# A change to a kernel

A Trainium2 kernel in raw Bass. Each change is traced through the code before it is run; then its result is given, and at the end why.

## The inputs

The reference program's inputs, by name, type and shape:

~~~text
L0_attn_a_x: float32 [8, 512, 256]
L0_attn_a_w_attn: float32 [768, 256]
L0_attn_a_b_attn: float32 [768]
L0_attn_a_w_proj: float32 [256, 256]
L0_attn_a_b_proj: float32 [256]
L0_attn_a_w_assign: float32 [64, 256]
L0_attn_b_w_qkv: float32 [256, 768]
L0_attn_b_w_proj: float32 [256, 256]
L0_ffn_router_w: float32 [8, 256]
L0_ffn_router_b: float32 [8]
L0_ffn_expert_w: float32 [8, 256, 256]
L0_ffn_expert_b: float32 [8, 256]
~~~

## The kernel

This version passes the check below. Parts that the changes do not touch are left out, as marked.

~~~python
import concourse.bass as bass
from concourse import mybir
from contextlib import ExitStack
fp32 = mybir.dt.float32
bf16 = mybir.dt.bfloat16
ALU = mybir.AluOpType
ACT = mybir.ActivationFunctionType
AX = mybir.AxisListType
P = 128
B, T, C = 8, 512, 256
H, HD = 16, 16
NT = T // P
# ... lines 13 to 16 left out
        for ahead, item in step:
# ... lines 18 to 22 left out
        for par in range(2):
# ... lines 24 to 30 left out
class Uses:
# ... lines 32 to 34 left out
    def at(self, name):
        i = self.names.index(name)
        return i % len(self.banks), i // len(self.banks)
    def claim(self, pe, n, name):
        b, k = self.at(name)
        pe.wait_ge(self.empty[b], n * self.per[b] + (k + 1))
        return self.banks[b]
    def filled(self, ins, name):
        ins.then_inc(self.full[self.at(name)[0]], 1)
    def filled_bank(self, eng, n, name):
        b, k = self.at(name)
        eng.wait_ge(self.full[b], n * self.per[b] + (k + 1))
        return self.banks[b]
    def emptied(self, ins, name):
        ins.then_inc(self.empty[self.at(name)[0]], 1)
    def brought_out(self, eng, n, names, claimed=None):
        for b in range(len(self.banks)):
            ks = [self.at(x)[1] for x in names if self.at(x)[0] == b]
            if ks and (claimed is None or self.at(claimed)[0] != b):
                eng.wait_ge(self.empty[b], n * self.per[b] + (max(ks) + 2))
# ... lines 55 to 60 left out
def ln_rstd(nc, dve, stats, mean, rstd, scr, s_var, s_sqrt):
    me, mo = stats[:, :, 1], stats[:, :, 4]
    half, dif, var, std = (scr[:, i, :] for i in range(4))
# ... lines 64 to 66 left out
    tt(out=var, in0=stats[:, :, 2], in1=stats[:, :, 5], op=ALU.add).then_inc(s_var, 1)
    dve.wait_ge(s_var, 3)
    nc.vector.tensor_scalar(mean[:], half, 0.5, None, ALU.mult).then_inc(s_var, 1)
    nc.vector.tensor_scalar(var, var, 1.0 / C, EPS, ALU.mult, ALU.add).then_inc(s_var, 1)
    nc.vector.tensor_scalar(dif, dif, 0.5, None, ALU.mult).then_inc(s_var, 1)
    dve.wait_ge(s_var, 6)
    tt(out=half, in0=dif, in1=dif, op=ALU.mult).then_inc(s_var, 1)
    dve.wait_ge(s_var, 7)
    tt(out=var, in0=var, in1=half, op=ALU.add).then_inc(s_var, 1)
    dve.wait_ge(s_sqrt, 1)
    nc.vector.reciprocal(rstd[:], std).then_inc(s_var, 1)
    dve.wait_ge(s_var, 9)
    tt(out=half, in0=rstd[:], in1=rstd[:], op=ALU.mult).then_inc(s_var, 1)
    dve.wait_ge(s_var, 10)
    tt(out=half, in0=half, in1=var, op=ALU.mult).then_inc(s_var, 1)
    dve.wait_ge(s_var, 11)
    nc.vector.tensor_scalar(half, half, -0.5, 1.5, ALU.mult, ALU.add).then_inc(s_var, 1)
    dve.wait_ge(s_var, 12)
    tt(out=rstd[:], in0=rstd[:], in1=half, op=ALU.mult).then_inc(s_var, 1)
# ... lines 86 to 89 left out
def cluster_attention(nc, X, stats, ident, w, s_x, more_loads):
    with ExitStack() as ctx:
        sb = lambda name, shape, dt=fp32: ctx.enter_context(nc.sbuf_tensor("a_" + name, shape, dt))
        sem = lambda name: ctx.enter_context(nc.semaphore("a_" + name))
# ... lines 94 to 96 left out
        HQ = 4
        UNITS = NT * (H // HQ)
        DV = HD + 1
        HH = 2
        H8 = H // HH
# ... lines 102 to 117 left out
        xn = sb("xn", [P, NT, C])
# ... lines 119 to 129 left out
        qT = sb("qT", [P, 2, HH, T])
        kT = sb("kT", [P, HH, T])
# ... lines 132 to 134 left out
        V = [sb(f"V{e}", [P, 2, NT, H, DV]) for e in range(2)]
# ... lines 136 to 142 left out
        S, TB, O, PB, MB = bank[0:2], bank[2:4], bank[4], bank[5:7], bank[7]
        PREP = ["xn", "lg", "xT0", "xT1", "lgT", "q0", "lexp", "k0", "k1", "lsum", "wT", "q1", "xb", "v0", "xbT",
# ... lines 145 to 163 left out
        s_zero = sem("zeroed")
# ... lines 165 to 190 left out
        def _(sp):
# ... lines 192 to 201 left out
            for dst, src in loads:
                sp.dma_start(dst, src).then_inc(s_const, 16)
            more_loads(sp)
            sp.wait_ge(s_zero, 2)
# ... lines 206 to 217 left out
        def _(pool):
            nc.gpsimd.memset(bdK[:], 0.0).then_inc(s_zero, 1)
            for e in range(2):
                last = nc.gpsimd.memset(V[e][:], 1.0)
            last.then_inc(s_zero, 1)
            pool.wait_ge(s_zero, 2)
            pool.wait_ge(s_const, LOADS)
            def body(item, n, par):
                if item == "xn":
                    pool.wait_ge(s_xn, (n + 1) * NT)
                    xb = X[:, bass.ds(n * NT, NT), :]
                    nc.gpsimd.tensor_tensor(out=xb, in0=xb, in1=bp[:].unsqueeze(1).broadcast_to([P, NT, C]),
                                            op=ALU.add).then_inc(s_bias, 1)
# ... lines 231 to 243 left out
        def _(dve):
# ... lines 245 to 248 left out
            dve.wait_ge(s_zero, 2)
            def body(item, n, par):
                if item == "xn":
                    for t in range(NT):
                        tt = n * NT + t
                        V_.tensor_scalar(xn[:, t, :], X[:, bass.ds(tt, 1), :], mean[:, bass.ds(tt, 1)],
                                         rstd[:, bass.ds(tt, 1)], ALU.subtract, ALU.mult).then_inc(s_xn, 1)
                elif item == "lg":
                    for t in range(NT):
                        dve.wait_ge(s_xn, n * NT + (t + 1))
                        V_.tensor_tensor_reduce(
                            out=dump[:], in0=xn[:, t, :], in1=wassign[:, t, :], scale=1.0, scalar=0.0,
                            op0=ALU.mult, op1=ALU.add, accum_out=logit[:, t:t + 1]).then_inc(s_logit, 1)
# ... lines 262 to 269 left out
                elif item == "lsum":
                    ex = lexp[:].rearrange("t (c j) -> t c j", j=8)
                    dve.wait_ge(s_lexp, n + 1)
                    V_.tensor_reduce(out=lsum[:], in_=ex, axis=AX.X, op=ALU.add).then_inc(s_lsum, 1)
                    dve.wait_ge(s_lsum, n * 3 + 2)
                    V_.reciprocal(lmax[:], lsum[:]).then_inc(s_lsum, 1)
# ... lines 276 to 284 left out
                elif item in ("q0", "q1"):
                    hh = int(item[1])
# ... lines 287 to 291 left out
                elif item in ("k0", "k1"):
                    hh = int(item[1])
# ... lines 294 to 327 left out
                elif item.startswith("norm"):
# ... lines 329 to 332 left out
                    V_.reciprocal(rsum[:, t % 2, :], o[:, :, HD:DV]).then_inc(s_rsum, 1)
                    dve.wait_ge(s_rsum, n * NT + (t + 1))
                    V_.tensor_tensor(
                        out=y[:, t % 2, :].rearrange("p (h d) -> p h d", h=H), in0=o[:, :, 0:HD],
                        in1=rsum[:, t % 2, :].unsqueeze(2).broadcast_to([P, H, HD]), op=ALU.mult).then_inc(s_y, 1)
# ... lines 338 to 349 left out
        def _(act):
            ln_sqrt(nc, act, scr, s_var, s_sqrt)
            def body(item, n, par):
# ... lines 353 to 355 left out
                elif item == "lexp":
                    pre.brought_out(act, n, ["lgT"])
                    nc.scalar.activation(lexp[:], lrow[:], ACT.Exp).then_inc(s_lexp, 1)
# ... lines 359 to 370 left out
                elif item == "vcl":
                    pre.brought_out(act, n, ["ckv"])
                    for e, r in ((0, 64), (1, 0)):
                        nc.scalar.activation(
                            V[e][r:r + 64, par, :, :, 0:HD],
                            cvb[r:r + 64, :].rearrange("p (h d) -> p h d", h=H).unsqueeze(1)
                            .broadcast_to([64, NT, H, HD]), ACT.Copy).then_inc(s_vc, 1)
# ... lines 378 to 382 left out
                elif item.startswith("turn"):
# ... lines 384 to 386 left out
                    nc.scalar.activation(pT[:, u % 2], TB[u % 2][:].rearrange("p (h q) -> p h q", h=HQ),
                                         ACT.Copy).then_inc(s_pT, 1)
# ... lines 389 to 394 left out
        def _(pe):
            mm = nc.tensor.matmul
# ... lines 397 to 399 left out
            pe.wait_ge(s_zero, 2)
            def body(item, n, par):
# ... lines 402 to 446 left out
                elif item.startswith("score"):
                    u = int(item[5:])
                    t, hq = u // 4, u % 4
                    hh, h0 = hq // 2, (hq % 2) * HQ
# ... lines 451 to 502 left out
def moe_ffn(nc, X, stats, ident, weights, phase, more_loads, out):
    with ExitStack() as ctx:
        sb = lambda name, shape, dt=fp32: ctx.enter_context(nc.sbuf_tensor(f"f{phase}_" + name, shape, dt))
        sem = lambda name: ctx.enter_context(nc.semaphore(f"f{phase}_" + name))
# ... lines 507 to 510 left out
        xn = sb("xn", [P, NT, C])
# ... lines 512 to 558 left out
        def _(dve):
            ln_rstd(nc, dve, stats, mean, rstd, scr, s_var, s_sqrt)
            dve.wait_ge(weights.loaded, weights.all)
            V = nc.vector
            TTE = [P, NT, E]
            def body(item, n, par):
                def steps_from(first):
                    count = [first]
                    def step(ins):
                        ins.then_inc(s_route, 1)
                        count[0] += 1
                        dve.wait_ge(s_route, n * ROUTE + count[0])
                    return step
                if item == "xn":
                    for t in range(NT):
                        tt = n * NT + t
                        V.tensor_scalar(xn[:, t, :], X[:, bass.ds(tt, 1), :], mean[:, bass.ds(tt, 1)],
                                        rstd[:, bass.ds(tt, 1)], ALU.subtract, ALU.mult).then_inc(s_xn, 1)
                elif item == "shift":
                    gb = routed.filled_bank(dve, n, "lg")
                    step = steps_from(0)
# ... lines 580 to 586 left out
                elif item == "first":
                    step = steps_from(2)
# ... lines 589 to 594 left out
                elif item == "coef":
                    dve.wait_ge(s_ex, n + 1)
                    step = steps_from(6)
# ... lines 598 to 611 left out
                elif item[0] == "y":
# ... lines 613 to 619 left out
                    V.scalar_tensor_tensor(out=a, in0=gb[:, 0:C], scalar=coef[:, par, t, 2 * j:2 * j + 1], in1=a,
                                           op0=ALU.mult, op1=ALU.add).then_inc(s_acc, 1)
# ... lines 622 to 634 left out
        def _(act):
            ln_sqrt(nc, act, scr, s_var, s_sqrt)
            def body(item, n, par):
# ... lines 638 to 640 left out
                elif item == "exp":
                    act.wait_ge(s_route, n * ROUTE + 2)
                    nc.scalar.activation(ex[:], sh[:], ACT.Exp).then_inc(s_ex, 1)
            steps(act, STEP, body)
        @block.tensor
        def _(pe):
            mm = nc.tensor.matmul
# ... lines 648 to 650 left out
            pe.wait_ge(weights.loaded, weights.all)
# ... lines 652 to 684 left out
def landmark_attention(nc, X, stats, ident, weights):
    with ExitStack() as ctx:
        sb = lambda name, shape, dt=fp32: ctx.enter_context(nc.sbuf_tensor("b_" + name, shape, dt))
        sem = lambda name: ctx.enter_context(nc.semaphore("b_" + name))
        M = 64
        HH, H8 = 2, 8
        NS = H // 2
        AW = M + HD
        ITERS = 6
# ... lines 694 to 700 stand in the diff
        xn = sb("xn", [P, NT, C])
        xT = sb("xT", [P, 2, T])
        qT = sb("qT", [P, 2, HH, T])
# ... lines 704 to 722 stand in the diff
        zbd = sb("zbd", [P, NS, 2 * HD])
        nmax = sb("nmax", [P, NS])
        esum = sb("esum", [P, 2, NS])
        pc = sb("pc", [P, 2, T])
        p3T = sb("p3T", [P, 2, NT, P])
        amax = sb("amax", [P, RING, H8])
        asum = sb("asum", [P, RING, 2, H8])
        pa = sb("pa", [P, RING, T])
        p1T = sb("p1T", [P, NS, T])
# ... lines 732 to 743 stand in the diff
        last_at = [0, 2, 3, 4, 5, 6, 7]
# ... lines 745 to 751 stand in the diff
                STEP.append((0, LAST[last_at.index(k)]))
            for m in range(k * len(fill2) // len(inverse), (k + 1) * len(fill2) // len(inverse)):
                STEP += [(2, x) for x in fill2[m]]
            if k >= A_FROM:
# ... lines 756 to 758 left out
        s_zero, s_var, s_sqrt = sem("zeroed"), sem("variance"), sem("sqrt_done")
        s_xn = sem("xn_ready")
        s_lm = sem("landmark_steps")
        s_k2e = sem("kernel2_exp")
        s_k2 = sem("kernel2_steps")
        s_dinv = sem("dinv_ready")
        s_cmax = sem("kernel3_max")
        s_rinv = sem("kernel3_sum_inverse")
        s_amax = sem("kernel1_max")
        s_asub = sem("kernel1_shifted")
        s_aexp = sem("kernel1_exp")
        s_asum = sem("kernel1_sum_steps")
# ... lines 771 to 777 stand in the diff
        def banks_used(ahead, names, banks, label):
            order = [x for a, x in STEP if a in ahead and x in names]
            return Uses(banks, [sem(f"{label}_full{i}") for i in range(len(banks))],
                        [sem(f"{label}_empty{i}") for i in range(len(banks))], order)
        early = banks_used((2,), [x for x in PREP + sum(SQUARE, []) if x not in ("xn", "e2", "m2")]
                           + [f"{k}{u}" for k in ("sc", "tc", "w") for u in range(NS)], EARLY, "early")
        late = banks_used((1,), [f"{k}{u}" for k in ("sa", "ta") for u in range(NA)], LATE, "late")
        late = Uses(late.banks, late.full, late.empty, late.names + LAST)
        def step(n, i, gr):
            return n * (ITERS * len(GROUPS)) + (i * len(GROUPS) + gr + 1)
# ... lines 788 to 796 stand in the diff
                if item[:2] == "sa":
                    u = int(item[2:])
                    late.brought_out(pool, n, [item])
                    pool.wait_ge(s_amax, n * NA + (u + 1))
# ... lines 801 to 803 left out
                    pool.wait_ge(s_asub, n * NA + (u + 1))
                    pool.nop(nofuse=True)
                elif item[:2] == "na":
                    u = int(item[2:])
                    pool.wait_ge(s_asum, n * (2 * NA) + (2 * u + 2))
                    p = heads(pa[:, u % RING])
                    nc.gpsimd.tensor_tensor(out=p, in0=p,
                                            in1=asum[:, u % RING, 1].unsqueeze(2).broadcast_to([P, H8, M]),
                                            op=ALU.mult).then_inc(s_norm, 1)
                    pool.wait_ge(s_norm, n * NA + (u + 1))
                    pool.nop(nofuse=True)
            steps(pool, STEP, body)
        @block.vector
        def _(dve):
# ... lines 818 to 824 stand in the diff
                    for t in range(NT):
                        tt = n * NT + t
                        V.tensor_scalar(xn[:, t, :], X[:, bass.ds(tt, 1), :], mean[:, bass.ds(tt, 1)],
                                        rstd[:, bass.ds(tt, 1)], ALU.subtract, ALU.mult).then_inc(s_xn, 1)
                elif item in LM:
                    isk, hh, lm = item[0] == "k", int(item[1]), LM[item]
                    src = kT[:, hh, :] if isk else qT[:, par, hh, :]
                    dst = bdKl[:, par, hh] if isk else bdQ[:, hh]
                    ls = lsum[:, 2 * isk + hh, :]
                    early.brought_out(dve, n, [item])
                    V.tensor_reduce(out=ls, in_=src.rearrange("p (m j) -> p m j", j=T // M), axis=AX.X,
# ... lines 836 to 888 stand in the diff
                    V.tensor_reduce(out=nmax[:, s:s + 1], in_=gb[:], axis=AX.X, op=ALU.max,
                                    negate=True).then_inc(s_cmax, 1)
                elif item[0] == "w":
                    s = int(item[1:])
                    gb = early.filled_bank(dve, n, item)
                    V.reciprocal(esum[:, 1, s:s + 1], esum[:, 0, s:s + 1]).then_inc(s_rinv, 1)
                    dve.wait_ge(s_rinv, n * NS + (s + 1))
# ... lines 896 to 902 left out
                elif item[:2] == "na":
                    u = int(item[2:])
                    dve.wait_ge(s_aexp, n * NA + (u + 1))
                    V.tensor_reduce(out=asum[:, u % RING, 0], in_=pa[:, u % RING].rearrange("p (h m) -> p h m", m=M),
                                    axis=AX.X, op=ALU.add).then_inc(s_asum, 1)
                    dve.wait_ge(s_asum, n * (2 * NA) + (2 * u + 1))
                    V.reciprocal(asum[:, u % RING, 1], asum[:, u % RING, 0]).then_inc(s_asum, 1)
                elif item[0] == "R":
# ... lines 911 to 917 stand in the diff
                    V.scalar_tensor_tensor(out=tm[:, a:b, k], in0=square, scalar=-3.75,
                                           in1=aw3[:, a:b, k], op0=ALU.mult, op1=ALU.add).then_inc(s_tm, 1)
                elif item[0] == "N":
                    i, gr = int(item[1]), int(item[3])
                    a, b = GROUPS[gr]
                    k = slice(0, AW) if i < ITERS - 1 else slice(M, AW)
# ... lines 924 to 936 stand in the diff
                        r = slice(64 * e, 64 * e + 64)
                        last = V.tensor_tensor(
                            out=zbd[r, :, HD * e:HD * e + HD],
                            in0=gb[r, 0:NS * HD].rearrange("p (s d) -> p s d", d=HD),
                            in1=dinv[r, par].unsqueeze(2).broadcast_to([64, NS, HD]), op=ALU.mult)
# ... lines 942 to 952 left out
        def _(act):
            ln_sqrt(nc, act, scr, s_var, s_sqrt)
            A = nc.scalar.activation
            def body(item, n, par):
                if item in ("xT0", "xT1"):
                    early.emptied(A(xT[:, int(item[2]), :], early.filled_bank(act, n, item)[:], ACT.Copy), item)
                elif item in ("q0", "q1"):
                    early.emptied(A(qT[:, par, int(item[1]), :], early.filled_bank(act, n, item)[:], ACT.Copy,
                                    scale=float(HD) ** -0.5), item)
                elif item in ("k0", "k1"):
                    early.emptied(A(kT[:, int(item[1]), :], early.filled_bank(act, n, item)[:], ACT.Copy), item)
                elif item in ("v0", "v1"):
                    j = 2 * int(item[1])
# ... lines 966 to 977 stand in the diff
                    act.wait_ge(s_cmax, n * NS + (s + 1))
                    if s < 2:
                        b, k = early.at(f"tc{NS - 2 + s}")
                        wait_later(act, early.full[b], (n - 1) * early.per[b] + (k + 1))
                    else:
                        early.filled_bank(act, n, f"tc{s - 2}")
                    early.emptied(A(pc[:, s % 2], gb[:], ACT.Exp, bias=nmax[:, s:s + 1],
                                    accum_out=esum[:, 0, s:s + 1]), f"sc{s}")
                elif item[:2] == "tc":
                    s = int(item[2:])
                    gb = early.filled_bank(act, n, item)
                    early.emptied(A(p3T[:, s % 2], gb[:].rearrange("p (j q) -> p j q", j=4), ACT.Copy), item)
                elif item[:2] == "sa":
                    u = int(item[2:])
                    gb = late.filled_bank(act, n, item)
                    act.wait_ge(s_amax, n * NA + (u + 1))
                    if u >= RING:
                        late.filled_bank(act, n, f"ta{u - RING}")
                    else:
                        b, k = late.at(f"ta{NA - RING + u}")
                        wait_later(act, late.full[b], (n - 1) * late.per[b] + (k + 1))
                    late.emptied(A(pa[:, u % RING], gb[:], ACT.Copy), item)
                elif item[:2] == "ea":
                    u = int(item[2:])
# ... lines 1002 to 1026 stand in the diff
        @block.tensor
        def _(pe):
            mm = nc.tensor.matmul
# ... lines 1030 to 1038 stand in the diff
                    kc = int(item[2])
                    for t in range(NT):
                        if kc == 0:
                            pe.wait_ge(s_xn, n * NT + (t + 1))
# ... lines 1043 to 1048 left out
                                  start=(kc == 0), stop=(kc == 1))
                elif item in ("v0", "v1"):
                    for j in range(2):
                        t = 2 * int(item[1]) + j
# ... lines 1053 to 1083 stand in the diff
                    for j in range(4):
                        last = nc.tensor.transpose(gb[:, j * P:(j + 1) * P], pc[:, s % 2, j * P:(j + 1) * P], ident[:])
                elif item[0] == "w":
                    s = int(item[1:])
                    early.brought_out(pe, n, [f"tc{s}"], item)
                    for t in range(NT):
                        for j in range(4):
                            hd = 2 * s + j // 2
# ... lines 1092 to 1099 stand in the diff
                    for j in range(4):
                        last = nc.tensor.transpose(gb[:, j * P:(j + 1) * P], pa[:, u % RING, j * P:(j + 1) * P],
                                                   ident[:])
# ... lines 1103 to 1136 stand in the diff
                    late.brought_out(pe, n, ["Z", f"ta{NA - 1}", f"ta{NA - 2}"], item)
                    for j in range(4):
                        last = mm(gb[32 * j:32 * j + 32, :], zbd[:, 4 * hh + j, :], p1T[:, 4 * hh + j, :],
                                  start=True, stop=True)
# ... lines 1141 to 1149 left out
class Weights:
    def __init__(self, nc, ctx, label, parts):
        self.tensors = [ctx.enter_context(nc.sbuf_tensor(f"{label}_{name}", shape, fp32)) for name, shape, _ in parts]
        self.loaded = ctx.enter_context(nc.semaphore(f"{label}_loaded"))
        self.loads = []
        for dst, (_, _, src) in zip(self.tensors, parts):
# ... lines 1156 to 1160 left out
    def load(self, sp):
        for dst, src in self.loads:
            sp.dma_start(dst, src).then_inc(self.loaded, 16)
def expert_weights(nc, ctx, w):
    return Weights(nc, ctx, "experts", [
        ("router", [P, 2, E], w["r_wT"].rearrange("(k p) e -> p k e", p=P)),
        ("router_bias", [P, E], w["r_b"].partition_broadcast(P)),
        ("w", [P, 2, E, C], [w["e_wT"][:, kc * P:(kc + 1) * P, :].rearrange("e p o -> p e o") for kc in range(2)]),
        ("bias", [E, C], w["e_b"]), ("rank", [P, E], w["rank"])])
def landmark_weights(nc, ctx, w):
# ... lines 1171 to 1177 stand in the diff
        block = ctx.enter_context(nc.Block())
        @block.sync
        def _(sp):
            xv = x.rearrange("b (t p) c -> b p t c", p=P)
# ... lines 1182 to 1184 left out
        def _(pool):
            nc.gpsimd.memset(ident[:], 0.0).then_inc(s_id, 1)
# ... lines 1187 to 1190 left out
def build(nc, w, out):
    with ExitStack() as ctx:
        X = ctx.enter_context(nc.sbuf_tensor("X", [P, B * NT, C], fp32))
        stats = ctx.enter_context(nc.sbuf_tensor("stats", [P, B * NT, 6], fp32))
        ident = ctx.enter_context(nc.sbuf_tensor("ident", [P, P], fp32))
# ... lines 1196 to 1203 left out
def _tables():
# ... lines 1205 to 1210 left out
    S = np.stack([np.sin(ang), np.cos(ang)], axis=-1).reshape(ncl + gs, HD).astype(np.float32)
# ... lines 1212 to 1222 left out
    local = (col // gs)[None, :] == (row // gs)[:, None]
    seen = np.where(local[:, None, :], (col % gs)[None, None, :] <= (row % gs)[:, None, None],
                    (col % gs)[None, None, :] < (g * per)[:, :, None])
    maska = np.where(seen, 0.0, -1e30)
# ... lines 1227 to 1233 stand in the diff
    c = np.ascontiguousarray
    i = {k: np.asarray(v) for k, v in i.items()}
    return {"x": c(i["L0_attn_a_x"]),
            "a_w_attnT": c(i["L0_attn_a_w_attn"].T), "a_w_projT": c(i["L0_attn_a_w_proj"].T),
# ... lines 1238 to 1253 left out
~~~

## The check

Each version is built for the chip and then run in the instruction-level simulator with its race detector on. The run must end, and the outputs must be finite and agree with the reference within bounds. A version can fail by a data race, a semaphore race, a deadlock, NaN or inf, wrong values, a read of memory that it has not written, or a refusal by the build. The simulator fills memory that was never written with NaN and refuses most reads of bytes that still belong to an earlier tile. The race detector takes semaphore waits and drains, with what follows from them, as order. Queue order serves between TensorE's matmuls and transposes, except in the row-tile case below; on another engine it does not order a compute instruction's write after an earlier compute instruction's read, whatever the distance. It also counts as data races, when nothing orders them, two engines on one PSUM bank and 32-partition quadrant, reads included; two matmuls from different row tiles of one tiling mode into one bank and quadrant; and two Pool instructions in which different Q7 cores both read or both write the same 16 partitions, the cores being counted from each operand's start partition. A wait on an engine's compute instruction covers its earlier compute instructions. Most reads of SBUF or PSUM bytes last written under another tensor's name are refused, padding included.

## Change 1, to the kernel above

~~~diff
--- before.py
+++ after.py
@@ -694,7 +694,7 @@
         GROUPS = [(0, 4), (4, 8)]
         NA = NT * HH
         RING = 5
-        wq, wp, hmask, bones = weights.tensors
+        wq, wp, parity, bones = weights.tensors
         rstd = sb("rstd", [P, B * NT])
         mean = sb("mean", [P, B * NT])
         scr = sb("scr", [P, 4, B * NT])
@@ -704,19 +704,18 @@
         kT = sb("kT", [P, HH, T])
         vv = sb("vv", [P, NT, C])
         lsum = sb("lsum", [P, 4, M])
-        klm = sb("klm", [P, HH, P])
-        bdQ = sb("bdQ", [P, HH, H8, M])
-        bdKl = sb("bdKl", [P, 2, HH, H8, M])
+        klm = sb("klm", [P, HH, M])
+        bdQ = sb("bdQ", [P, HH, 2, M])
+        bdKl = sb("bdKl", [P, 2, HH, 2, M])
         k2 = sb("k2", [P, NS, M])
         k2max = sb("k2max", [P, NS])
         k2sum = sb("k2sum", [P, NS])
-        bdK2 = sb("bdK2", [P, 2, NS, P])
-        k2T = sb("k2T", [P, NS, P])
+        k2n = sb("k2n", [P, 2, NS, M])
+        k2T = sb("k2T", [P, NS, M])
         dmax = sb("dmax", [P, NS])
         dinv = sb("dinv", [P, 2, NS])
         aw = sb("aw", [P, 2, NS, AW])
-        abd = sb("abd", [P, 2, NS, P])
-        rbd = sb("rbd", [P, NS, P])
+        sq = sb("sq", [P, NS, M])
         aw3 = sb("aw3", [P, NS, AW])
         uq = sb("uq", [P, NS, AW])
         tm = sb("tm", [P, NS, AW])
@@ -732,12 +731,13 @@
         svT = sb("svT", [P, HH, T])
         bank = [ctx.enter_context(nc.psum_tensor(f"b_bank{i}", [P, 512], fp32)) for i in range(8)]
         EARLY, LATE, I = bank[0:4], bank[4:6], bank[6:8]
-        PREP = ["xn", "xT0", "xT1", "q0", "k0", "q1", "k1", "v0", "v1", "S20", "S21"]
-        SQUARE = [["e2"], [], ["m2"], [], [], ["kT0"], ["kT1"], ["d0"], ["d1"], ["A0"], ["A1"]]
-        cunits = [[f"{kind}{k - lag}" for kind, lag in (("sc", 0), ("tc", 2), ("w", 3), ("ec", 0))
-                   if 0 <= k - lag < NS] for k in range(NS + 3)]
-        aunits = [[f"{kind}{k - lag}" for kind, lag in (("ta", 4), ("sa", 0), ("ea", 1), ("na", 2))
-                   if 0 <= k - lag < NA] for k in range(NA + 4)]
+        PREP = ["xn", "xT0", "xT1", "q0", "k0", "q1", "k1", "v0", "v1", "S20", "S21", "S22", "S23"]
+        SQUARE = [["e2"], ["m2"], ["kT"], ["d"], ["A"]]
+        cunits = [[f"{kind}{2 * (k - lag) + i}" for kind, lag in (("sc", 0), ("tc", 1), ("w", 2), ("ec", 0))
+                   for i in range(2) if 0 <= k - lag < NS // 2] for k in range(NS // 2 + 2)]
+        aunits = [[f"{kind}{u}" for kind, u in (("ta", k - 4), ("sa", k if k % 2 == 0 else -1),
+                                                ("sa", k + 1 if k % 2 == 0 else -1), ("ea", k - 1), ("na", k - 2))
+                   if 0 <= u < NA] for k in range(NA + 4)]
         inverse = [f"{half}{i}.{gr}" for i in range(ITERS) for half in "RN" for gr in range(len(GROUPS))]
         LAST = ["Z", "sv0", "sv1"] + [f"pj{t}" for t in range(NT)]
         A_FROM = 8
@@ -745,7 +745,8 @@
         STEP = []
         fill2 = [["xn"], []] + [[x] for x in PREP[1:]]
         for k, group in enumerate(cunits):
-            fill2 += [group] + [x for x in SQUARE[k:k + 1] if x]
+            half = len(group) // 2
+            fill2 += [group[:half], group[half:]] + SQUARE[k:k + 1]
         for k, item in enumerate(inverse):
             STEP.append((1, item))
             if k in last_at:
@@ -771,7 +772,7 @@
         s_norm = sem("kernel1_normalised")
         s_sq = sem("square_done")
         s_aw3 = sem("aw3_ready")
-        s_rbd = sem("square_placed")
+        s_sqc = sem("square_copied")
         s_tm = sem("tm_ready")
         s_pd = sem("product_done")
         s_aw = sem("aw_ready")
@@ -788,9 +789,8 @@
         block = ctx.enter_context(nc.Block())
         @block.gpsimd
         def _(pool):
-            for z in (bdK2, zbd, klm, rbd):
-                nc.gpsimd.memset(z[:], 0.0).then_inc(s_zero, 1)
-            pool.wait_ge(s_zero, 4)
+            nc.gpsimd.memset(zbd[:], 0.0).then_inc(s_zero, 1)
+            pool.wait_ge(s_zero, 1)
             def heads(x):
                 return x.rearrange("p (h m) -> p h m", m=M)
             def body(item, n, par):
@@ -818,7 +818,7 @@
             V = nc.vector
             ln_rstd(nc, dve, stats, mean, rstd, scr, s_var, s_sqrt)
             dve.wait_ge(weights.loaded, weights.all)
-            dve.wait_ge(s_zero, 4)
+            dve.wait_ge(s_zero, 1)
             LM = {"q0": 0, "k0": 2, "q1": 5, "k1": 7}
             def body(item, n, par):
                 if item == "xn":
@@ -836,53 +836,40 @@
                                     op=ALU.add).then_inc(s_lm, 1)
                     dve.wait_ge(s_lm, n * 10 + (lm + 1))
                     if isk:
-                        V.tensor_scalar(klm[:, hh, 0:M], ls, M / T, None, ALU.mult).then_inc(s_lm, 1)
+                        V.tensor_scalar(klm[:, hh, :], ls, M / T, None, ALU.mult).then_inc(s_lm, 1)
                     V.scalar_tensor_tensor(
-                        out=dst, in0=ls.unsqueeze(1).broadcast_to([P, H8, M]), scalar=M / T,
-                        in1=hmask[:].unsqueeze(2).broadcast_to([P, H8, M]),
+                        out=dst, in0=ls.unsqueeze(1).broadcast_to([P, 2, M]), scalar=M / T,
+                        in1=parity[:].unsqueeze(2).broadcast_to([P, 2, M]),
                         op0=ALU.mult, op1=ALU.mult).then_inc(s_lm, 1)
-                elif item in ("S20", "S21"):
+                elif item[:2] == "S2":
                     j = int(item[2])
-                    s2 = early.filled_bank(dve, n, item)[:].rearrange("p (s m) -> p s m", m=P)[:, :, 0:M]
-                    mx = k2max[:, 4 * j:4 * j + 4]
+                    s2 = early.filled_bank(dve, n, item)[:, 0:P].rearrange("p (s m) -> p s m", m=M)
+                    mx = k2max[:, j:NS:4]
                     V.tensor_reduce(out=mx, in_=s2, axis=AX.X, op=ALU.max).then_inc(s_k2, 1)
-                    dve.wait_ge(s_k2, n * 6 + (j + 1))
-                    early.emptied(V.tensor_tensor(out=k2[:, 4 * j:4 * j + 4], in0=s2,
-                                                  in1=mx.unsqueeze(2).broadcast_to([P, 4, M]),
+                    dve.wait_ge(s_k2, n * 7 + (j + 1))
+                    early.emptied(V.tensor_tensor(out=k2[:, j:NS:4, :], in0=s2,
+                                                  in1=mx.unsqueeze(2).broadcast_to([P, 2, M]),
                                                   op=ALU.subtract), item)
                 elif item == "m2":
                     dve.wait_ge(s_k2e, n + 1)
                     V.tensor_reduce(out=k2sum[:], in_=k2[:], axis=AX.X, op=ALU.add).then_inc(s_k2, 1)
-                    dve.wait_ge(s_k2, n * 6 + 3)
+                    dve.wait_ge(s_k2, n * 7 + 5)
                     V.reciprocal(k2max[:], k2sum[:]).then_inc(s_k2, 1)
-                    dve.wait_ge(s_k2, n * 6 + 4)
-                    for e in range(2):
-                        r = slice(64 * e, 64 * e + 64)
-                        V.tensor_tensor(out=bdK2[r, par, :, 64 * e:64 * e + 64], in0=k2[r],
-                                        in1=k2max[r, :].unsqueeze(2).broadcast_to([64, NS, M]),
-                                        op=ALU.mult).then_inc(s_k2, 1)
-                elif item in ("d0", "d1"):
-                    j = int(item[1])
+                    dve.wait_ge(s_k2, n * 7 + 6)
+                    V.tensor_tensor(out=k2n[:, par], in0=k2[:], in1=k2max[:].unsqueeze(2).broadcast_to([P, NS, M]),
+                                    op=ALU.mult).then_inc(s_k2, 1)
+                elif item == "d":
                     gb = early.filled_bank(dve, n, item)
-                    early.emptied(V.tensor_reduce(out=dmax[:, 4 * j:4 * j + 4],
-                                                  in_=gb[:].rearrange("p (s m) -> p s m", m=P),
+                    early.emptied(V.tensor_reduce(out=dmax[:], in_=gb[:].rearrange("p (s m) -> p s m", m=M),
                                                   axis=AX.X, op=ALU.max), item)
-                    if j == 1:
-                        early.brought_out(dve, n, ["d0", "d1"])
-                        V.reciprocal(dinv[:, par], dmax[:]).then_inc(s_dinv, 1)
-                elif item in ("A0", "A1"):
-                    j = int(item[1])
+                    early.brought_out(dve, n, ["d"])
+                    V.reciprocal(dinv[:, par], dmax[:]).then_inc(s_dinv, 1)
+                elif item == "A":
                     gb = early.filled_bank(dve, n, item)
                     dve.wait_ge(s_dinv, n + 1)
-                    ss = slice(4 * j, 4 * j + 4)
-                    g4 = gb[:].rearrange("p (s m) -> p s m", m=P)
-                    for e in range(2):
-                        r = slice(64 * e, 64 * e + 64)
-                        V.tensor_tensor(out=aw[r, par, ss, 0:M], in0=g4[r, :, r],
-                                        in1=dinv[r, par, ss].unsqueeze(2).broadcast_to([64, 4, M]), op=ALU.mult)
                     early.emptied(V.tensor_tensor(
-                        out=abd[:, par, ss], in0=g4, in1=dinv[:, par, ss].unsqueeze(2).broadcast_to([P, 4, P]),
-                        op=ALU.mult), item)
+                        out=aw[:, par, :, 0:M], in0=gb[:].rearrange("p (s m) -> p s m", m=M),
+                        in1=dinv[:, par].unsqueeze(2).broadcast_to([P, NS, M]), op=ALU.mult), item)
                 elif item[:2] == "sc":
                     s = int(item[2:])
                     gb = early.filled_bank(dve, n, item)
@@ -911,7 +898,7 @@
                     i, gr = int(item[1]), int(item[3])
                     a, b = GROUPS[gr]
                     k = slice(0, AW) if i < ITERS - 1 else slice(M, AW)
-                    dve.wait_ge(s_rbd, step(n, i, gr))
+                    dve.wait_ge(s_sqc, step(n, i, gr))
                     square = I[gr][:, 0:(b - a) * AW].rearrange("p (s m) -> p s m", m=AW)[:, :, k]
                     V.scalar_tensor_tensor(out=uq[:, a:b, k], in0=aw[:, par, a:b, k], scalar=7.0,
                                            in1=square, op0=ALU.mult, op1=ALU.subtract)
@@ -924,13 +911,8 @@
                     dve.wait_ge(s_tm, step(n, i, gr))
                     dve.wait_ge(s_pd, step(n, i, gr))
                     prod = I[gr][:, 0:(b - a) * AW].rearrange("p (s m) -> p s m", m=AW)
-                    last = V.tensor_tensor(out=aw[:, par, a:b, k], in0=prod[:, :, k], in1=tm[:, a:b, k], op=ALU.add)
-                    if i < ITERS - 1:
-                        for e in range(2):
-                            r = slice(64 * e, 64 * e + 64)
-                            last = V.tensor_tensor(out=abd[r, par, a:b, r], in0=prod[r, :, 0:M],
-                                                   in1=tm[r, a:b, 0:M], op=ALU.add)
-                    last.then_inc(s_aw, 1)
+                    V.tensor_tensor(out=aw[:, par, a:b, k], in0=prod[:, :, k], in1=tm[:, a:b, k], op=ALU.add)\
+                     .then_inc(s_aw, 1)
                 elif item == "Z":
                     gb = late.filled_bank(dve, n, item)
                     for e in range(2):
@@ -966,12 +948,11 @@
                     early.emptied(A(vv[:, j:j + 2, :], early.filled_bank(act, n, item)[:]
                                     .rearrange("p (t c) -> p t c", t=2), ACT.Copy), item)
                 elif item == "e2":
-                    early.brought_out(act, n, ["S20", "S21"])
+                    early.brought_out(act, n, [f"S2{j}" for j in range(4)])
                     A(k2[:], k2[:], ACT.Exp).then_inc(s_k2e, 1)
-                elif item in ("kT0", "kT1"):
-                    j = 4 * int(item[2])
-                    early.emptied(A(k2T[:, j:j + 4, :], early.filled_bank(act, n, item)[:]
-                                    .rearrange("p (s m) -> p s m", m=P), ACT.Copy), item)
+                elif item == "kT":
+                    early.emptied(A(k2T[:], early.filled_bank(act, n, item)[:].rearrange("p (s m) -> p s m", m=M),
+                                    ACT.Copy), item)
                 elif item[:2] == "ec":
                     s = int(item[2:])
                     gb = early.filled_bank(act, n, f"sc{s}")
@@ -1002,25 +983,22 @@
                     act.wait_ge(s_asub, n * NA + (u + 1))
                     A(pa[:, u % RING], pa[:, u % RING], ACT.Exp).then_inc(s_aexp, 1)
                 elif item[:2] == "ta":
-                    t, hh = int(item[2:]) // 2, int(item[2:]) % 2
+                    tp, r = int(item[2:]) // 4, int(item[2:]) % 4
                     gb = late.filled_bank(act, n, item)
-                    late.emptied(A(p1T[:, 4 * hh:4 * hh + 4, t * P:(t + 1) * P],
-                                   gb[:].rearrange("p (j q) -> p j q", j=4), ACT.Copy), item)
+                    late.emptied(A(p1T[:, r:NS:4, tp * 2 * P:(tp + 1) * 2 * P].rearrange("p s (t q) -> p t s q", t=2),
+                                   gb[:].rearrange("p (t s q) -> p t s q", t=2, s=HH), ACT.Copy), item)
                 elif item[0] == "R":
                     i, gr = int(item[1]), int(item[3])
                     a, b = GROUPS[gr]
                     if i == 0 and gr == 0:
-                        early.brought_out(act, n, ["A0", "A1"] + [f"w{s}" for s in range(NS)])
+                        early.brought_out(act, n, ["A"] + [f"w{s}" for s in range(NS)])
                     k = slice(0, AW) if i < ITERS - 1 else slice(M, AW)
                     if i > 0:
                         act.wait_ge(s_aw, step(n, i - 1, gr))
                     A(aw3[:, a:b, k], aw[:, par, a:b, k], ACT.Copy, scale=3.25).then_inc(s_aw3, 1)
                     act.wait_ge(s_sq, step(n, i, gr))
                     square = I[gr][:, 0:(b - a) * AW].rearrange("p (s m) -> p s m", m=AW)
-                    for e in range(2):
-                        r = slice(64 * e, 64 * e + 64)
-                        last = A(rbd[r, a:b, r], square[r, :, 0:M], ACT.Copy, scale=0.25)
-                    last.then_inc(s_rbd, 1)
+                    A(sq[:, a:b, :], square[:, :, 0:M], ACT.Copy, scale=0.25).then_inc(s_sqc, 1)
                 elif item[:2] == "sv":
                     late.emptied(A(svT[:, int(item[2]), :], late.filled_bank(act, n, item)[:], ACT.Copy), item)
             steps(act, STEP, body)
@@ -1030,9 +1008,11 @@
             for sm in (*early.empty, *late.empty):
                 pe.sem_inc(sm, 1)
             pe.wait_ge(weights.loaded, weights.all)
-            pe.wait_ge(s_zero, 4)
+            pe.wait_ge(s_zero, 1)
             def body(item, n, par):
                 use = early if item in early.names else late if item in late.names else None
+                if item[:2] in ("sc", "sa") and int(item[2:]) % 2:
+                    return
                 gb = use.claim(pe, n, item) if use else None
                 last = None
                 if item[:2] == "xT":
@@ -1053,31 +1033,36 @@
                         for kc in range(2):
                             last = mm(gb[:, j * C:(j + 1) * C], xT[:, kc, t * P:(t + 1) * P],
                                       wq[:, kc, 2 * C:3 * C], start=(kc == 0), stop=(kc == 1))
-                elif item in ("S20", "S21"):
-                    hh = int(item[2])
+                elif item[:2] == "S2":
+                    j = int(item[2])
+                    r = slice(32 * j, 32 * j + 32)
                     pe.wait_ge(s_lm, (n + 1) * 10)
-                    for j in range(4):
-                        last = mm(gb[:, j * P:(j + 1) * P], bdQ[:, hh, 2 * j:2 * j + 2, :], klm[:, hh, :],
-                                  start=True, stop=True)
-                elif item in ("d0", "d1"):
-                    j = int(item[1])
-                    last = mm(gb[:], bones[:], bdK2[:, par, 4 * j:4 * j + 4, :], start=True, stop=True)
-                elif item in ("kT0", "kT1"):
-                    pe.wait_ge(s_k2, (n + 1) * 6)
-                    for j in range(4):
-                        s = 4 * int(item[2]) + j
-                        last = nc.tensor.transpose(gb[:, j * P:(j + 1) * P], bdK2[:, par, s, :], ident[:])
-                elif item in ("A0", "A1"):
-                    early.brought_out(pe, n, [f"kT{item[1]}"], item)
-                    for j in range(4):
-                        s = 4 * int(item[1]) + j
-                        last = mm(gb[:, j * P:(j + 1) * P], k2T[:, s, :], k2T[:, s, :], start=True, stop=True)
+                    for hh in range(HH):
+                        last = mm(gb[:, hh * M:(hh + 1) * M], bdQ[r, hh], klm[r, hh, :], start=True, stop=True)
+                elif item == "d":
+                    last = mm(gb[:], bones[:], k2n[:, par], start=True, stop=True)
+                elif item == "kT":
+                    pe.wait_ge(s_k2, (n + 1) * 7)
+                    for s in range(NS):
+                        for e in range(2):
+                            r = slice(64 * e, 64 * e + 64)
+                            last = mm(gb[r, s * M:(s + 1) * M], k2n[r, par, s, :], ident[r, r], start=True, stop=True)
+                elif item == "A":
+                    early.brought_out(pe, n, ["kT"], item)
+                    for s in range(NS):
+                        for e in range(2):
+                            r = slice(64 * e, 64 * e + 64)
+                            last = mm(gb[r, s * M:(s + 1) * M], k2T[r, s, :], k2T[r, s, :], start=True, stop=True)
                 elif item[:2] == "sc":
                     s = int(item[2:])
                     if s == 0:
                         pe.wait_ge(s_lm, (n + 1) * 10)
-                    last = mm(gb[:], bdQ[:, s // 4, 2 * (s % 4):2 * (s % 4) + 2, :], kT[:, s // 4, :],
-                              start=True, stop=True)
+                    other = early.claim(pe, n, f"sc{s + 1}")
+                    for i, g in ((0, gb), (1, other)):
+                        r = slice(32 * ((s + i) % 4), 32 * ((s + i) % 4) + 32)
+                        last = mm(g[:], bdQ[r, s // 4], kT[r, s // 4, :], start=True, stop=True)
+                        early.filled(last, f"sc{s + i}")
+                    return
                 elif item[:2] == "tc":
                     s = int(item[2:])
                     early.brought_out(pe, n, [f"sc{s}"], item)
@@ -1092,8 +1077,19 @@
                             last = mm(gb[32 * j:32 * j + 32, 0:HD], p3T[:, s % 2, t, 32 * j:32 * j + 32],
                                       vv[:, t, hd * HD:(hd + 1) * HD], start=(t == 0), stop=(t == NT - 1))
                 elif item[:2] == "sa":
-                    t, hh = int(item[2:]) // 2, int(item[2:]) % 2
-                    last = mm(gb[:], qT[:, par, hh, t * P:(t + 1) * P], bdKl[:, par, hh], start=True, stop=True)
+                    u = int(item[2:])
+                    tp, r0 = u // 4, u % 4
+                    pair = (gb, late.claim(pe, n, f"sa{u + 1}"))
+                    for t in range(2):
+                        for hh in range(HH):
+                            q = slice((2 * tp + t) * P, (2 * tp + t + 1) * P)
+                            c = slice((2 * t + hh) * P, (2 * t + hh + 1) * P)
+                            for i in range(2):
+                                r = slice(32 * (r0 + i), 32 * (r0 + i) + 32)
+                                last = mm(pair[i][:, c], qT[r, par, hh, q], bdKl[r, par, hh], start=True, stop=True)
+                                if t == 1 and hh == HH - 1:
+                                    late.filled(last, f"sa{u + i}")
+                    return
                 elif item[:2] == "ta":
                     u = int(item[2:])
                     pe.wait_ge(s_norm, n * NA + (u + 1))
@@ -1103,34 +1099,33 @@
                 elif item[0] == "R":
                     i, gr = int(item[1]), int(item[3])
                     if i == 0 and gr == 0:
-                        early.brought_out(pe, n, ["A0", "A1"] + [f"w{s}" for s in range(NS)])
+                        early.brought_out(pe, n, ["A"] + [f"w{s}" for s in range(NS)])
                     if i > 0:
                         pe.wait_ge(s_aw, step(n, i - 1, gr))
                     a, b = GROUPS[gr]
                     for s in range(a, b):
-                        last = mm(I[gr][:, (s - a) * AW:(s - a + 1) * AW], abd[:, par, s, :], aw[:, par, s, :],
-                                  start=True, stop=True)
+                        for e in range(2):
+                            r = slice(64 * e, 64 * e + 64)
+                            last = mm(I[gr][r, (s - a) * AW:(s - a + 1) * AW], aw[r, par, s, 0:M], aw[r, par, s, :],
+                                      start=True, stop=True)
                     last.then_inc(s_sq, 1)
                 elif item[0] == "N":
                     i, gr = int(item[1]), int(item[3])
                     a, b = GROUPS[gr]
                     pe.wait_ge(s_tm, step(n, i, gr))
+                    k = slice(0, AW) if i < ITERS - 1 else slice(M, AW)
                     for s in range(a, b):
-                        if i < ITERS - 1:
-                            last = mm(I[gr][:, (s - a) * AW:(s - a + 1) * AW], rbd[:, s, :], uq[:, s, :],
-                                      start=True, stop=True)
-                        else:
-                            for j in range(4):
-                                r = slice(32 * j, 32 * j + 32)
-                                last = mm(I[gr][r, (s - a) * AW + M:(s - a + 1) * AW], rbd[:, s, r],
-                                          uq[:, s, M:AW], start=True, stop=True)
+                        c = slice((s - a) * AW + k.start, (s - a) * AW + k.stop)
+                        for e in range(2):
+                            r = slice(64 * e, 64 * e + 64)
+                            last = mm(I[gr][r, c], sq[r, s, :], uq[r, s, k], start=True, stop=True)
                     last.then_inc(s_pd, 1)
                 elif item == "Z":
                     pe.wait_ge(s_aw, step(n, ITERS - 1, len(GROUPS) - 1))
                     for s in range(NS):
-                        for j in range(4):
-                            r = slice(32 * j, 32 * j + 32)
-                            last = mm(gb[r, s * HD:(s + 1) * HD], bdK2[:, par, s, r], aw[:, par, s, M:AW],
+                        for e in range(2):
+                            r = slice(64 * e, 64 * e + 64)
+                            last = mm(gb[r, s * HD:(s + 1) * HD], k2n[r, par, s, :], aw[r, par, s, M:AW],
                                       start=True, stop=True)
                 elif item[:2] == "sv":
                     hh = int(item[2])
@@ -1171,7 +1166,7 @@
     return Weights(nc, ctx, "landmarks", [
         ("qkv", [P, 2, 3 * C], w["b_w_qkv"].rearrange("(k p) n -> p k n", p=P)),
         ("proj", [P, 2, C], w["b_w_proj"].rearrange("(k p) n -> p k n", p=P)),
-        ("head_mask", [P, 8], w["headmask"]), ("block_ones", [P, P], w["blockones"])])
+        ("parity", [P, 2], w["parity"]), ("block_ones", [P, P], w["blockones"])])
 def begin(nc, x, X, ident, s_x):
     with ExitStack() as ctx:
         s_id = ctx.enter_context(nc.semaphore("identity"))
@@ -1227,7 +1222,7 @@
     f = lambda a: np.ascontiguousarray(a, dtype=np.float32)
     rank = np.broadcast_to(E - np.arange(E), (P, E))
     return {"rank": f(rank), "tabq": f(tabq), "tabk": f(tabk), "tabc": f(tabc), "own16": f(own16), "maska": f(maska),
-            "headmask": f(np.arange(P)[:, None] // HD == np.arange(8)[None]),
+            "parity": f(np.arange(P)[:, None] // HD % 2 == np.arange(2)[None]),
             "blockones": f(np.arange(P)[:, None] // 64 == (np.arange(P)[None] // 64))}
 def _layout(i):
     import numpy as np
~~~

### Trace

1. Hunks in order.
- The `hmask` weight becomes `parity` [P,2].
- `klm`, `bdQ`, `bdKl`, `k2T` shrink. `bdK2` becomes `k2n`, `abd` goes, and `rbd` becomes `sq`.
- PREP gains S22 and S23. SQUARE, `cunits`, `aunits` and the `fill2` split are rewritten.
- `s_rbd` becomes `s_sqc`, and `s_zero` counts to 1.
- DVE: landmarks, S2, m2, d, A and N. The `s_k2` count goes from 6 to 7.
- ACT: e2, kT, ta and R. PE: S2, d, kT, A, sc/sa in pairs, R, N, Z with row slices. `p3T`, `pc` and the ACT `tc` item are untouched.

2. Zeroing. One memset increments `s_zero` to 1, and the Pool, DVE and PE waits ask for 1. Do the unzeroed buffers need zeros? `klm[:, hh, :]` is written in full, `bdQ` and `bdKl` are written over [P,2,M], and `k2n[:, par]` and `sq[:, a:b, :]` over 128 partitions. No stale part remains; `zbd` keeps its memset.

3. Landmark values. `parity` is p//16 %2 == e, so rows 32j..32j+31 hold heads 2j and 2j+1 of a half, each masked into its 64 columns. That equals the old pair of the eight-head mask restricted to the nonzero rows. `s_lm` still gets 2+3+2+3 = 10 per trip.

4. S2. Item S2j uses rows 32j only, with two matmuls into columns 0:64 and 64:128 of one bank. One row tile per bank, so the row-tile collision does not arise. DVE writes `k2[:, j:NS:4, :]`, units j and j+4, which matches hh*4+j. `s_k2`: four maxima, then the sum makes 5, the reciprocal 6, the product 7. The waits ask for j+1, 5, 6 and, on PE, 7. These agree.

5. kT, A, R, N and Z take K=64 at rows 64e and write partitions 64e..64e+63. Do two row tiles meet in one quadrant? e=0 writes quadrants 0-1 and e=1 writes 2-3, so they stay apart. kT with `ident[r, r]` gives the transpose of each block. `d` streams 8*64 = 512 columns, one bank. The sums per half match the old block-diagonal form.

6. `sq` reuse: ACT writes for trip i after `s_sq` of R i, which PE issues after N i-1. PE completes matmuls in program order, so the earlier read is over. `aw` is overwritten by DVE only after `s_pd`, later than R's matmuls, and after `s_tm`, whose inputs include `aw3`.

7. sa pairs. `aunits` at k=0,2,4,6 place sa k and sa k+1 together. With RING 5, ACT's sa5 waits for full ta0. Unit 4 has ta0 before sa4 and sa5, and unit 6 has ta2 before sa7. That closes without a cycle. Each sa bank receives one row tile, r0+i. The ta destination `r:NS:4` with t and s gives units r and r+4, the right order.

8. Early order, from `cunits`:
k=0: sc0 sc1 ec0 ec1.
k=1: sc2 sc3 tc0 tc1 ec2 ec3.
k=2: sc4 sc5 tc2 tc3 w0 w1 ec4 ec5.
k=3: sc6 sc7 tc4 tc5 w2 w3 ec6 ec7.
k=4: tc6 tc7 w4 w5. k=5: w6 w7.
Names in order: eight xT..v uses (0-7), S20-S23 8-11, sc0-sc3 12-15, tc0 16, tc1 17, sc4 18, sc5 19, tc2 20, tc3 21, w0 22, w1 23, kT 24, sc6 25, sc7 26, tc4 27, tc5 28, w2 29, w3 30, d 31, tc6 32, tc7 33, w4 34, w5 35, A 36, w6 37, w7 38. Paired claims are adjacent names in different banks.

9. `pc` has two slots. ec2 waits for full tc0, and PE issues tc0 with no dependence on ec2. Each later ec has its tc in the same group, ahead of it. No loop of waits appears.

10. `p3T` also has two slots. ACT at tc s: `gb = early.filled_bank(act, n, item)` then `A(p3T[:, s % 2], ...)`. PE at w s reads `p3T[:, s % 2, t, ...]` after `brought_out(pe, n, [f"tc{s}"], item)`. What holds tc s back until w(s-2) has read? Formerly tc had lag 2 and w lag 3, so w0 came a unit before tc2 on PE, and full tc2 implied that w0 was done. Now tc2 and tc3 precede w0 and w1.

11. First trip: w0 (22, bank 2) claims after sc4 (18) is emptied, by ec4 on ACT. ACT meets tc2 and tc3 before ec4. So w0 starts after slot 0 was overwritten by tc2: it multiplies unit 2's probabilities with unit 0's values. Ordered, finite, and wrong. w2 (29, bank 1) behind sc6 (25) behaves likewise, since ec6 follows tc4 on ACT.

12. Last pair: w4 (34, bank 2) has w3 (30) as its predecessor, emptied by DVE. `brought_out` asks only for tc4 (27, bank 3). The other side: ACT's copy for tc6 (32, bank 0) waits only for the tc6 transposes, issued before w4. So ACT writes `p3T[:, 0]` while PE may be reading it for w4, unless something between orders them.

13. What lies between? `fill2` has 2+12+12+5 = 31 entries; [tc6,tc7] is 26, [w4,w5] is 27. At k=20 entries 25-26 go out, at k=21 entry 27. The inverse item between is R5.1, and PE waits there for `s_aw` of iteration 4, group 1, which DVE produced for the item at k=19, before tc6. tc7 (33) claims after w2 (29), emptied by DVE, and asks for sc7, emptied by ec7, ahead of tc6 on ACT. The placing of late units after k=8 is in left-out lines; a ta there claims against a bank use two back and an `s_norm` from earlier units, so it gives no visible wait on the tc6 copy. Step 12 stands: the write and the read have no order, and w5 with tc7 is the same.

14. Weighing. Both effects share one cause: the doubled lag with two `p3T` slots. The unordered ACT write against PE read would be reported by the detector during the run. The wrong values of w0 are certain too, but show only at the final comparison. Other places closed. Forecast: a data race on `p3T`, with wrong values as the alternative.

Verdict before the run: it fails with a data race (chance of passing: 4 in 100).

### Result

The version failed with a data race.

~~~text
RaceCondition: Single-core race (core 0)
WRITE(b_p3T) without proper synchronization with prior op READ(b_p3T) which is PE instruction #4106, but this WRITE is only synchronized with PE instructions through #4101.
Prior Instruction I-9313 :  PE Matmult wait:S[b_early_empty3]>=8 out=[dt.float32@b_bank2_set:[[512, 32], [1, 16]]] in=[dt.float32@b_vv_set+128:[[1024, 128], [1, 16]], dt.float32@b_p3T_set:[[1024, 128], [1, 32]]] start_tensor_calc=True stop_tensor_calc=False tile_size=(128, 32) tile_position=(0, 0) 
Current Instruction I-8154 : ACT Activation wait:S[b_early_full0]>=9 out=[dt.float32@b_p3T_set:[[1024, 128], [1, 512]]] in=[dt.float32@b_bank0_set:[[512, 128], [1, 512]], 0, 1, 0] func=ActivationFunctionType.Copy  update:S[b_early_empty0]++1
~~~

## Trying a fix

Step 12 found it. `b_early_full0`>=9 is tc6's copy; `b_early_empty3`>=8 is w4 waiting on tc4, and `b_vv_set+128` is head 8, w4's first. #4101 to #4106 fits tc6's last transpose, tc7's four, then w4. Four slots also cure step 11; a wait for w0 at tc2 would deadlock.

~~~diff
--- before.py
+++ after.py
@@ -724,5 +724,5 @@
         esum = sb("esum", [P, 2, NS])
         pc = sb("pc", [P, 2, T])
-        p3T = sb("p3T", [P, 2, NT, P])
+        p3T = sb("p3T", [P, 4, NT, P])
         amax = sb("amax", [P, RING, H8])
         asum = sb("asum", [P, RING, 2, H8])
@@ -968,5 +968,5 @@
                     s = int(item[2:])
                     gb = early.filled_bank(act, n, item)
-                    early.emptied(A(p3T[:, s % 2], gb[:].rearrange("p (j q) -> p j q", j=4), ACT.Copy), item)
+                    early.emptied(A(p3T[:, s % 4], gb[:].rearrange("p (j q) -> p j q", j=4), ACT.Copy), item)
                 elif item[:2] == "sa":
                     u = int(item[2:])
@@ -1075,5 +1075,5 @@
                         for j in range(4):
                             hd = 2 * s + j // 2
-                            last = mm(gb[32 * j:32 * j + 32, 0:HD], p3T[:, s % 2, t, 32 * j:32 * j + 32],
+                            last = mm(gb[32 * j:32 * j + 32, 0:HD], p3T[:, s % 4, t, 32 * j:32 * j + 32],
                                       vv[:, t, hd * HD:(hd + 1) * HD], start=(t == 0), stop=(t == NT - 1))
                 elif item[:2] == "sa":
~~~

With four slots tc s overwrites unit s-4, and PE issues w0 and w1 before tc4, and w2 and w3 before tc6; the full count that the copy awaits therefore covers the old reads. The next trip's tc0 comes after w4 likewise. No semaphore count changes. The buffer grows by 4 KiB per partition, less than `abd` alone gave back. The remaining risk is a later fault that this race hid, in the inverse or the paired sa units. Chance of passing: 83 in 100.

The patched version passed the check.

The passing run confirms that four slots remove the reported race and that no later fault fails this check; the patched version was not run on a chip. The patch cures the fault: each unit's data now survives until its `w` has read it, with no added wait. It keeps the pairs and lags and gives up 4 KiB per partition. The deadlock named for a wait at `tc2` follows from the code, but was not run.

## Why change 1 failed

The code and message decide it: the count that ACT awaits must come after the PE read of the slot it overwrites. In the passing kernel `w4` stood a unit before `tc6`, so a full `tc6` implied that read was over. A chip would be harmed: the Trainium skill's overview states that engines synchronise only through semaphores, and the code forces `w0` to read `tc2`'s data even without a race (not run).

The trace in hindsight. The trace's forecast was right, by the right cause; steps 10 and 12 decided it. Recounted: 39 early names, 31 `fill2` entries, entries 25-26 at k=20 and 27 at k=21. Step 13 puts R5.1 between them and rests partly on left-out lines. The message leaves four PE instructions between #4101 and #4106, too few for R5.1's eight matmuls, so the flagged trip likely ran its early items without the inverse. Step 11's wrong values follow from the code but were not seen, since the race stopped the run. In the patched version `tc2` writes another slot than the one `w0` reads, and `w5` and `tc7` no longer share one.

To carry over. When a software pipeline's lags or the size of its units change, or its items are reordered, recheck for each rotating buffer that each overwrite of a slot is ordered after the last read of the old data, for example because the reader's engine issues that read ahead of the instruction whose completion releases the overwrite; if it is not, add slots or order, and check that any new or reordered wait closes no cycle.
